# A change to a kernel

A Trainium2 kernel in raw Bass. Each change is traced through the code before it is run; then its result is given, and at the end why.

## The kernel

This version passes the check below. Parts that the changes do not touch are left out, as marked.

~~~python
from contextlib import ExitStack
import concourse.bass as bass
from concourse import mybir
ALU = mybir.AluOpType
ACT = mybir.ActivationFunctionType
AX_X = mybir.AxisListType.X
F32 = mybir.dt.float32
BF16 = mybir.dt.bfloat16
I32 = mybir.dt.int32
U32 = mybir.dt.uint32
P = 128
BIG = 1.0e20
# ... lines 13 to 15 left out
def build_gated_layers(nc, x, ctx_in, g_xattn, g_ffn, w_q, keys, w_tab, Wq, bq, Wk, bk, Wv, bv, Wo, bo,
                       W_router, b_router, W1, b1, W2, b2, out, stage=9):
    NB, NJ, D = x.shape
    NI = ctx_in.shape[1]
    TOK = NB * NJ
    LB = P // NB
    C = 100
    NS = NI // C
    assert NS * C == NI and NS < LB and D == P
    BS = LB * (NJ + NS - 2)
    STEPS = NJ + NS - 1
    PADJ = NS - 1
    JW = NJ + PADJ
    SLOT = C + 1
    PIECE = 500
    NPIECE = NI // PIECE
    SPP = PIECE // C
    TB = 5
    NTB = STEPS // TB
    assert NTB * TB == STEPS
    RING = 4
# ... lines 37 to 40 left out
    NH = 16
    DH = D // NH
    HQ = NH * NJ
# ... lines 44 to 49 stand in the diff
    with ExitStack() as ctx:
        def sb(name, shape, dt=F32):
            return ctx.enter_context(nc.sbuf_tensor(name, shape, dt))
        def sem(name):
            return ctx.enter_context(nc.semaphore(name))
        banks = ctx.enter_context(nc.psum_tensor("banks", [P, 8, 512], F32))
        ps = [banks[:, i, :] for i in range(8)]
        ctxT = sb("ctxT", [P, NB * NI])
        N_DIST, N_NAT, N_JUMP, N_R = NB * BS + P, RING * NS * D, NJ * C, (STEPS + 1) * SLOT
        arena = sb("arena", [P, N_DIST + N_NAT + N_JUMP + N_R])
# ... lines 60 to 64 left out
        N_B = TB * C
        work = sb("work", [P, 10 * N_B + TB * SLOT])
        mring = work[:, 0:2 * N_B]
        dts = work[:, 2 * N_B:4 * N_B]
        wk = [[work[:, (4 + 3 * a + i) * N_B:(5 + 3 * a + i) * N_B] for i in range(3)] for a in range(2)]
        gate = work[:, 10 * N_B:]
        taken = 0
        def later(rows, n, dt=F32):
            nonlocal taken
            words = n if dt == F32 else -(-n // 2)
            ap = work[0:rows, taken:taken + words]
            taken += words
            assert taken <= 10 * N_B + TB * SLOT
            return ap if dt == F32 else ap.bitcast(dt)
        twice1 = sb("twice1", [P, C])
        sq = jump[0:C, 0:NS * D]
        absum = jump[0:C, NS * D:NS * D + 2 * NS * NJ].rearrange("c (a n) -> c a n", a=2)
        dtmp = jump[0:C, NS * D + 2 * NS * NJ:NS * D + 3 * NS * NJ]
# ... lines 83 to 88 stand in the diff
        first = sb("first", [P, NB])
        pidx = sb("pidx", [P, 1], I32)
        lane_i = sb("lane_i", [P, 1], I32)
# ... lines 92 to 94 left out
        rowc2 = sb("rowc2", [C, NS])
        acc = sb("acc", [P, NJ])
        e_last = sb("e_last", [P, 1])
        hops = sb("hops", [P, 2, STEPS + 1])
        shf = sb("shf", [P, STEPS + 1])
        zt = mring[:, 0:NB * (NJ + 1)].rearrange("p (b j) -> p b j", b=NB)
        EB = work[0:C, 6 * N_B:6 * N_B + NB * (NJ + 1)].rearrange("c (b j) -> c b j", b=NB)
        Am = work[0:C, 5 * N_B:5 * N_B + NB * NJ].rearrange("c (a n) -> c a n", a=2)
        Pm = R[0:C, 0:NS * NB // 2 * NJ].rearrange("c (s n) -> c s n", s=NS)
        U = work[:, 8 * N_B:8 * N_B + NB // 2 * D].rearrange("p (t d) -> p t d", d=D)
        g4 = sb("g4", [P, 4])
        gt = sb("gt", [P, 4])
        x_tok = sb("x_tok", [TT, 4, D])
        xT = sb("xT", [P, TOK])
        xc = sb("xc", [P, TOK])
        xsq = sb("xsq", [P, TOK])
        rstd = sb("rstd", [P, TOK])
# ... lines 112 to 114 left out
        pad0 = sb("pad0", [P, 1])
# ... lines 116 to 128 left out
        gath = arena[0:TT, 0:4 * NHK * 2 * D].rearrange("p (t h d) -> p t h d", t=4, h=NHK)
        prod = later(P, NHK * D)
# ... lines 131 to 160 stand in the diff
        Wr = sb("Wr", [P, NE])
        brB = sb("brB", [TT, NE])
# ... lines 163 to 203 left out
        s_jump = sem("jumps_ready")
# ... lines 205 to 210 left out
        s_pm = sem("path_masks_ready")
        s_ex = sem("rows_summed")
# ... lines 213 to 216 left out
        s_out = sem("out_stored")
# ... lines 218 to 223 stand in the diff
        s_foldc = sem("fold_inputs_copied")
# ... lines 225 to 238 left out
        s_w = sem("attention_weights_loaded")
        s_w12 = sem("expert_weights_loaded")
        s_tab = sem("attention_tables_ready")
# ... lines 242 to 251 stand in the diff
        s_nmt = sem("negative_maxima_in_rows")
        s_nmc = sem("negative_maxima_copied")
        s_s2 = sem("column_scores_ready")
# ... lines 255 to 277 left out
        def _(sp):
            sp.dma_start(x_tok[:, :, :], x.rearrange("b j d -> (b j) d").rearrange("(t p) d -> p t d", t=4)
                         ).then_inc(s_x, 16)
            for b in range(NB):
                if b >= RING:
                    sp.wait_ge(s_ct, NPIECE * (b - RING + 1))
# ... lines 284 to 289 stand in the diff
                sp.dma_start(nat[:, b, :, :], ctx_in[b].rearrange("(s c) d -> c s d", c=C)
                             ).then_inc(s_nat2[b], 16)
            sp.wait_ge(s_dt, NTB * TB // DT_STEPS)
            for b in range(RING, NB):
# ... lines 294 to 296 left out
            sp.wait_ge(s_carry, 1)
# ... lines 298 to 301 left out
            sp.wait_ge(s_keyz, 1)
            sp.dma_start(wq_sb[:, :], w_q[:, :]).then_inc(s_keys, 16)
            kv = keys.rearrange("(m a) k p f -> a p k m f", a=2)
            for a in range(2):
# ... lines 306 to 316 stand in the diff
                q, half = 32 * (g % 4), g // 4
                sp.dma_start(WoAB[q:q + r, half, :], Wo[G * g:G * g + r, :]).then_inc(s_w, 16)
                sp.dma_start(bvAB[q:q + r, half:half + 1], bv[G * g:G * g + r].rearrange("(d a) -> d a", a=1)
                             ).then_inc(s_w, 16)
            sp.dma_start(Wr[:, :], W_router[:, :]).then_inc(s_w, 16)
            sp.dma_start(brB[:, :], bass.AP(tensor=b_router.tensor, offset=0, ap=[[0, TT], [1, NE]])
                         ).then_inc(s_w, 16)
# ... lines 324 to 332 stand in the diff
            sp.wait_ge(s_out, 16)
        @block.gpsimd
        def _(pool):
            n = 0
            def done(ins):
                nonlocal n
                n += 1
                ins.then_inc(s_pool, 1)
# ... lines 341 to 349 left out
            done(nc.gpsimd.affine_select(out=ident[:, :], in_=ident[:, :], compare_op=ALU.not_equal, fill=1.0,
                                         base=0, pattern=[[-1, P]], channel_multiplier=1))
            done(nc.gpsimd.affine_select(out=first[:, :], in_=first[:, :], compare_op=ALU.not_equal, fill=1.0,
                                         base=0, pattern=[[-LB, NB]], channel_multiplier=1))
            bv_ = blk[:, :].rearrange("p (b s) -> p b s", s=LB)
            done(nc.gpsimd.affine_select(out=bv_, in_=bv_, compare_op=ALU.is_ge, fill=0.0,
                                         base=0, pattern=[[-LB, NB], [0, LB]], channel_multiplier=1))
            pool.wait_ge(s_pool, n)
            nc.gpsimd.affine_select(out=bv_, in_=bv_, compare_op=ALU.is_ge, fill=0.0,
                                    base=LB - 1, pattern=[[LB, NB], [0, LB]], channel_multiplier=-1
                                    ).then_inc(s_const, 1)
            pool.wait_ge(s_bbe, 1)
            for b in range(NB):
# ... lines 363 to 365 left out
                nc.gpsimd.tensor_tensor(
                    absum[:, b % 2, :].rearrange("c (s j) -> c s j", j=NJ),
                    aa[:, b, :].unsqueeze(2).broadcast_to([C, NS, NJ]),
                    bbB[:, b * NJ:(b + 1) * NJ].unsqueeze(1).broadcast_to([C, NS, NJ]), ALU.add).then_inc(s_ab, 1)
            pool.wait_ge(s_const, 3)
            three = lambda a: a.rearrange("p (t c) -> p t c", c=C)
            def where_to(k):
                pool.wait_ge(s_sgn, k + 1)
# ... lines 374 to 379 stand in the diff
                t = k * TB
                nc.gpsimd.tensor_tensor(three(wk[k % 2][0][:, :]), R_slot(t, TB, 1, C), R_slot(t, TB, 0, C),
                                        ALU.subtract).then_inc(s_jin, 1)
# ... lines 383 to 398 stand in the diff
                    c = t * NHK + h
# ... lines 400 to 461 stand in the diff
            nc.gpsimd.memset(prod[0:NE, :], 0.0).then_inc(s_et, 1)
            pool.wait_ge(s_et, 2)
            nc.gpsimd.affine_select(out=sele, in_=sele, compare_op=ALU.not_equal, fill=1.0, base=0,
                                    pattern=[[-1, NE], [0, P]], channel_multiplier=1).then_inc(s_et, 1)
        @block.scalar
        def _(act):
# ... lines 468 to 474 left out
            nc.scalar.activation(xT[:, :], ps[0][:, 0:TOK], ACT.Copy).then_inc(s_xTe, 1)
# ... lines 476 to 496 left out
            def lane_distances(q):
# ... lines 498 to 500 left out
                nc.scalar.activation(dts[:, (q % 2) * PIECE:(q % 2 + 1) * PIECE], ps[q % 2][:, 0:PIECE],
                                     ACT.Copy).then_inc(s_dtc, 1)
            lane_distances(0)
            lane_distances(1)
            for k in range(NTB):
                if k + 2 < NTB:
                    lane_distances(k + 2)
                h, g = wk[k % 2][0], wk[k % 2][1]
                act.wait_ge(s_jin, 2 * k + 1)
                nc.scalar.activation(h[:, :], h[:, :], ACT.Sign, scale=-1.0).then_inc(s_act, 1)
                act.wait_ge(s_act, 2 * k + 1)
# ... lines 512 to 517 stand in the diff
            nc.scalar.activation(keyT[:, :], ps[7], ACT.Copy).then_inc(s_foldc, 1)
            for half in range(2):
                act.wait_ge(s_ex, half + 1)
                for par in range(2):
                    nc.scalar.activation(U[64 * par:64 * par + NJ, 2 * half:2 * half + 2, :],
                                         ps[6 + half][64 * par:64 * par + NJ, 0:2 * D].rearrange(
                                             "p (t d) -> p t d", d=D), ACT.Copy).then_inc(s_u, 1)
                if half == 0:
                    act.wait_ge(s_fold, 1)
                    nc.scalar.activation(fold[:, :], ps[1], ACT.Copy).then_inc(s_fold_sb, 1)
            def deviation(k):
                act.wait_ge(s_var, k + 1)
                nc.scalar.activation(rstd[:, :], ps[0][:, 0:TOK], ACT.Sqrt, bias=epsc[:, 0:1]).then_inc(s_std, 1)
            deviation(1)
            act.wait_ge(s_xnk, 1)
# ... lines 533 to 539 stand in the diff
                        act.wait_ge(s_vp, n + 1)
                        tail = NI - (NCH - 1) * P if i == NCH // 4 - 1 else P
                        for r, c0, c1 in ((P, 0, 4),) if tail == P else ((P, 0, 3), (tail, 3, 4)):
# ... lines 543 to 571 stand in the diff
                        act.wait_ge(s_ob, b)
                    nc.scalar.activation(Osb[:, 0:3 * NJ], ps[6][:, 0:3 * NJ], ACT.Copy)
                    nc.scalar.activation(Osb[0:32, 3 * NJ:6 * NJ], ps[6][0:32, 3 * NJ:6 * NJ], ACT.Copy)
                    nc.scalar.activation(Osb[32:64, 3 * NJ:4 * NJ], ps[6][32:64, 3 * NJ:4 * NJ], ACT.Copy
                                         ).then_inc(s_oc, 1)
                maxima_rows(0)
                for b in range(NB):
                    for c in range(NCH):
                        g = b * NCH + c
                        rows = min(P, NI - c * P)
                        act.wait_ge(s_s2, g + 1)
# ... lines 583 to 619 left out
        def _(ve):
            n = 0
            def link(ins):
                nonlocal n
                n += 1
                ins.then_inc(s_dve, 1)
                ve.wait_ge(s_dve, n)
# ... lines 627 to 634 left out
            nc.vector.memset(pad0[:, :], 0.0).then_inc(s_const, 1)
            ve.wait_ge(s_pool, 6)
            link(nc.vector.tensor_scalar(lane_i[:, :], pidx[:, :], LB - 1, None, ALU.bitwise_and))
# ... lines 638 to 643 stand in the diff
            link(nc.vector.memset(R[:, 0:SLOT], BIG))
            link(nc.vector.tensor_scalar(R[:, 0:1], lane[:, :], 0.0, BIG, ALU.is_gt, ALU.mult))
            nc.vector.scalar_tensor_tensor(out=twice[:, :], in0=lane[:, 0:1].broadcast_to([P, 2 * C]),
                                           scalar=2.0 * C, in1=twice[:, :], op0=ALU.mult, op1=ALU.add
# ... lines 648 to 652 left out
            def layernorm(k):
                ve.wait_ge(s_mean, k + 1)
                link(nc.vector.tensor_tensor(xc[:, :], xT[:, :], ps[0][:, 0:TOK], ALU.subtract))
                nc.vector.tensor_tensor(xsq[:, :], xc[:, :], xc[:, :], ALU.mult).then_inc(s_cen, 1)
# ... lines 657 to 665 left out
            def d2_of(b):
# ... lines 667 to 670 left out
                for part, (lo, hi) in enumerate(((0, 8), (8, NS))):
                    bank = ps[4 + 2 * (b % 2) + part]
# ... lines 673 to 686 left out
            def memory_layer():
# ... lines 688 to 727 left out
                nc.vector.scalar_tensor_tensor(out=xT[:, :], in0=ps[0][:, 0:TOK], scalar=gt[:, 2:3],
                                               in1=xT[:, :], op0=ALU.mult, op1=ALU.add).then_inc(s_xr, 1)
                ve.wait_ge(s_xr, 2)
# ... lines 731 to 737 stand in the diff
                    nc.vector.tensor_reduce(mx3[:, b % 2, u // NPIECE, u % NPIECE:u % NPIECE + 1],
                                            ps[k % 2][0:2 * NJ, 0:PIECE], AX_X, ALU.max).then_inc(s_mx, 1)
                def split_maxima(b):
                    ve.wait_ge(s_mx, UNITS * (b + 1))
                    if b >= 1:
                        ve.wait_ge(s_nmt, b)
# ... lines 744 to 875 left out
            for j in range(NJ - 1, 0, -1):
                if j < NJ - 1:
# ... lines 878 to 884 stand in the diff
            ve.wait_ge(s_hop, NJ - 1)
            nc.vector.tensor_tensor(zt[:, :, 1:NJ], ps[4][:, 1:NJ].unsqueeze(1).broadcast_to([P, NB, NJ - 1]),
                                    first[:, :].unsqueeze(2).broadcast_to([P, NB, NJ - 1]), ALU.mult)
            nc.vector.tensor_scalar(zt[:, :, NJ:NJ + 1], first[:, :].unsqueeze(2), 2.0 * (NI - 1), None, ALU.mult
                                    ).then_inc(s_z, 1)
# ... lines 890 to 908 stand in the diff
                out=xT[:, :].rearrange("p (t a j) -> p t a j", a=2, j=NJ)[:, :, 0, :],
# ... lines 910 to 919 left out
            nc.vector.memset(pad0[:, :], 0.0).then_inc(s_xr, 1)
# ... lines 921 to 927 left out
        def _(pe):
# ... lines 929 to 972 left out
            for q in range(STEPS // DT_STEPS):
                if q >= 2:
                    pe.wait_ge(s_dtc, q - 1)
                for i in range(DT_STEPS):
                    t = q * DT_STEPS + i
                    src = view(dist[:, :], [[JW - 1, P]], t + PADJ)
                    last = nc.tensor.transpose(ps[q % 2][:, i * C:(i + 1) * C], src, ident[0:C, 0:C])
                last.then_inc(s_dt, 1)
            for j in range(NJ - 1, 0, -1):
# ... lines 982 to 991 stand in the diff
            for c in range(8):
# ... lines 993 to 995 left out
            for half in range(2):
                pe.wait_ge(s_pm, half + 1)
                for i in range(NB // 2):
                    b = half * NB // 2 + i
                    pe.wait_ge(s_nat2[b], 16)
                    par, pair = b % 2, i // 2
                    for s in range(NS):
                        rows = nat[:, b, s, :] if b < RING else \
# ... lines 1004 to 1019 left out
            if stage >= 2:
# ... lines 1021 to 1026 left out
                pe.wait_ge(s_fold_sb, 1)
                for t in range(4):
# ... lines 1029 to 1035 stand in the diff
                            n = b * (NCH // 4) + i
                            if n >= 2:
                                pe.wait_ge(s_vc, n - 1)
                            for k in range(4):
                                c = 4 * i + k
                                rows = min(P, NI - c * P)
                                last = nc.tensor.matmul(ps[4 + n % 2][0:rows, k * D:(k + 1) * D],
# ... lines 1043 to 1055 stand in the diff
                last.then_inc(s_oT, 1)
            if stage >= 3:
                pe.wait_ge(s_xr, 2)
# ... lines 1059 to 1087 stand in the diff
                    rows = min(P, NI - c * P)
                    pe.wait_ge(s_exp, g + 1)
# ... lines 1090 to 1103 left out
                for b in range(NB):
                    pe.wait_ge(s_nmc, b + 1)
                    for c in range(NCH):
                        g = b * NCH + c
# ... lines 1108 to 1120 stand in the diff
                        if b + 1 < NB and c < UNITS // 3:
                            for u in range(3 * c, 3 * c + 3):
                                row_scores(b + 1, u)
                        if c == 3 and b >= 1:
                            pe.wait_ge(s_oc, b)
                            pe.wait_ge(s_nmc, b + 1)
# ... lines 1127 to 1207 left out
~~~

## The check

Each version is built for the chip and then run in the instruction-level simulator with its race detector on. The run must end, and the outputs must be finite and agree with the reference within bounds. A version can fail by a data race, a semaphore race, a deadlock, NaN or inf, wrong values, a read of memory that it has not written, or a refusal by the build. The simulator fills memory that was never written with NaN and refuses most reads of bytes that still belong to an earlier tile.

## Change 1, to the kernel above

~~~diff
--- before.py
+++ after.py
@@ -44,6 +44,9 @@
     NCH = -(-NI // P)
     VW = 6 * (3 * DH + 1)
     UNITS = NH // 2 * NPIECE
+    PRODUCTS = ((0, 0), (0, 1), (0, 2), (1, 0), (1, 1), (2, 0))
+    NPR = len(PRODUCTS) * 2 * DH
+    NKP = NB * NPIECE
     MAXROW_AT = 9
     NE, F = W1.shape[0], W1.shape[2]
     TT = TOK // 4
@@ -83,6 +86,13 @@
         aa = sb("aa", [C, NB, NS])
         bbB = jump[0:C, JQ:JQ + TOK]
         ident = sb("ident", [P, P])
+        Wk_sb = sb("Wk_sb", [P, D])
+        assert (NB - RING) * NS * D + 2 * PIECE <= N_DIST
+        o_kf = (NB - RING) * NS * D
+        kf = arena[:, o_kf:o_kf + 2 * PIECE].rearrange("p (r i) -> p r i", r=2)
+        kq = work[:, 2 * N_B:5 * N_B].bitcast(BF16).rearrange("p (r x i) -> p r x i", r=2, x=3)
+        key_parts = nc.dram_tensor("key_parts", (NB, 3, P, NI), BF16, kind="Internal").ap()
+        query_parts = nc.dram_tensor("query_parts", (3, P, 2 * TOK), BF16, kind="Internal").ap()
         meanw = sb("meanw", [P, P])
         ones = sb("ones", [P, P])
         blk = sb("blk", [P, P])
@@ -131,30 +141,31 @@
         vals = arena[:, o_nat:o_nat + NCH * NB * VW + 32]
         o_att = o_nat + NCH * NB * VW + 32
         Pt = arena[:, o_att:o_att + 2 * HQ].rearrange("p (r n) -> p r n", r=2)
-        Qb = arena[:, o_att + 2 * HQ:o_att + 4 * HQ].rearrange("p (r n) -> p r n", r=2)
-        Wq_sb, Wk_sb, Wv_sb = later(P, D), later(P, D), later(P, D)
+        KP = ctxT[:, :].bitcast(BF16).rearrange("p (r m i) -> p r m i", r=2, m=NH // 2)
+        QP = arena[:, o_att + 2 * HQ:o_att + 6 * HQ].bitcast(BF16).rearrange(
+            "p (m b n) -> p m b n", m=NH // 2, b=NB)
+        Qm = Pt.rearrange("p r n -> p (r n)")[:, 0:2 * TOK]
+        Wq_sb, Wv_sb = later(P, D), later(P, D)
         WoAB = later(P, 2 * D).rearrange("p (a d) -> p a d", a=2)
         bvAB = sb("bvAB", [P, 2])
         cols = sb("cols", [P, 3])
-        hm = sb("hm", [P, NH])
-        QT = later(P, TOK)
+        hm = sb("hm", [P, 2])
+        QS = later(P, 3 * 2 * TOK, BF16).rearrange("p (x n) -> p x n", x=3)
         mx3 = sb("mx3", [2 * NJ, 2, NH // 2, NPIECE])
         nmx = sb("nmx", [2 * NJ, NH // 2])
         npart = sb("npart", [2 * NJ, NH // 2, 3], BF16)
         identb = later(P, P, BF16)
-        NM = later(P, 2 * HQ, BF16).rearrange("p (r n) -> p r n", r=2)
-        ones3 = later(P, P, BF16)
-        Osb = arena[:, o_att + 4 * HQ:o_att + 4 * HQ + 6 * NJ]
-        num = arena[:, o_att + 4 * HQ + 6 * NJ:o_att + 4 * HQ + 12 * NJ]
-        OAB = arena[:, o_att + 4 * HQ + 12 * NJ:o_att + 4 * HQ + 12 * NJ + 2 * TOK].rearrange(
-            "p (a n) -> p a n", a=2)
-        assert o_att + 4 * HQ + 12 * NJ + 2 * TOK <= N_DIST + N_NAT + N_JUMP + N_R
+        Osb = arena[:, o_att + 6 * HQ:o_att + 6 * HQ + 6 * NJ]
+        assert o_att + 6 * HQ + 6 * NJ <= N_DIST + N_NAT + N_JUMP + N_R
+        num = later(P, 6 * NJ)
+        OAB = QS.rearrange("p x n -> p (x n)").bitcast(F32)[:, 0:2 * TOK].rearrange("p (a n) -> p a n", a=2)
         nd = later(P, 4 * NJ).rearrange("p (a n) -> p a n", a=2)
         mk = sb("mk", [P, 6])
         mku = sb("mku", [P, 2])
         sel = later(P, P)
         mk2 = sb("mk2", [P, 6])
         l32 = sb("l32", [P, 1])
+        maxrows = ps[7].bitcast(BF16)[NPR:NPR + 3, 0:HQ].rearrange("p (m n) -> p m n", m=NH // 2)
         W1s = arena[:, 0:NE * F].rearrange("p (e f) -> p e f", e=NE)
         W2s = arena[:, NE * F:2 * NE * F].rearrange("p (u d) -> p u d", d=D)
         assert 2 * NE * F <= N_DIST
@@ -218,6 +229,17 @@
         s_tabs = sem("attention_tables_step")
         s_lane32 = sem("row_of_quarter_ready")
         s_et = sem("expert_tables_step")
+        s_wk = sem("key_weights_loaded")
+        s_kr = sem("first_key_part_taken")
+        s_k2 = sem("second_key_part_ready")
+        s_ks = sem("keys_split")
+        s_kd = [sem("key_parts_stored_even"), sem("key_parts_stored_odd")]
+        s_kpl = [sem("key_parts_loaded_even"), sem("key_parts_loaded_odd")]
+        s_am = sem("path_starts_ready")
+        s_qs = sem("queries_split")
+        s_qd = sem("query_parts_stored")
+        s_qp = sem("query_parts_laid")
+        s_one = sem("ones_rows_ready")
         s_keyz = sem("key_tiles_zeroed")
         s_keys = sem("keys_loaded")
         s_foldT = sem("fold_inputs_transposed")
@@ -242,10 +264,8 @@
         s_vp = sem("values_projected")
         s_vc = sem("values_copied")
         s_kp = sem("keys_projected")
-        s_kc = sem("keys_copied")
+        s_kev = sem("keys_evacuated")
         s_q = sem("queries_projected")
-        s_qt = sem("queries_biased")
-        s_qb = sem("query_blocks_ready")
         s_s1 = sem("row_scores_ready")
         s_mx = sem("row_scores_reduced")
         s_np = sem("negative_maxima_split")
@@ -284,6 +304,9 @@
                     sp.wait_ge(s_sq, b - RING + 1)
                 sp.dma_start(nat[:, b % RING, :, :], ctx_in[b].rearrange("(s c) d -> c s d", c=C)
                              ).then_inc(s_nat[b], 16)
+            sp.dma_start(Wk_sb[:, :], Wk[:, :]).then_inc(s_wk, 16)
+            for i, src in enumerate((bq, bk, bo)):
+                sp.dma_start(cols[:, i:i + 1], src.rearrange("(d a) -> d a", a=1)).then_inc(s_wk, 16)
             for b in range(RING):
                 sp.wait_ge(s_ct, NPIECE * (b + RING + 1))
                 sp.wait_ge(s_sq, b + RING + 1)
@@ -306,11 +329,14 @@
                 for p in range(2):
                     sp.dma_start(keyn[NK * a:NK * (a + 1), 4 * p:4 * p + 4, 64 * a:64 * a + 64], kv[a, p]
                                  ).then_inc(s_keys, 16)
+            for n in range(NKP):
+                sp.wait_ge(s_ks, n + 1)
+                i = n % NPIECE
+                sp.dma_start(key_parts[n // NPIECE, :, :, i * PIECE:(i + 1) * PIECE].rearrange("x p i -> p x i"),
+                             kq[:, n % 2, :, :]).then_inc(s_kd[n % 2], 16)
             sp.wait_ge(s_wz, 1)
-            for dst, src in ((Wq_sb, Wq), (Wk_sb, Wk), (Wv_sb, Wv)):
+            for dst, src in ((Wq_sb, Wq), (Wv_sb, Wv)):
                 sp.dma_start(dst, src[:, :]).then_inc(s_w, 16)
-            for i, src in enumerate((bq, bk, bo)):
-                sp.dma_start(cols[:, i:i + 1], src.rearrange("(d a) -> d a", a=1)).then_inc(s_w, 16)
             G = 3 * DH
             for g in range(6):
                 r = min(G, D - G * g)
@@ -324,9 +350,28 @@
             sp.dma_start(b2s[:, :], b2.rearrange("e d -> d e"), allow_slow_non_contiguous=True).then_inc(s_w, 16)
             sp.dma_start(b1s[:, :], b1.rearrange("e (c p) -> p (e c)", p=P), allow_slow_non_contiguous=True
                          ).then_inc(s_w, 16)
+            def load_key_parts(b):
+                for c, (kx, _) in enumerate(PRODUCTS):
+                    sp.dma_start(KP[2 * DH * c:2 * DH * (c + 1), b % 2, :, :],
+                                 key_parts[b, kx].rearrange("(m r) i -> r m i", r=2 * DH)
+                                 ).then_inc(s_kpl[b % 2], 16)
+            for par in range(2):
+                sp.wait_ge(s_kd[par], 16 * NKP // 2)
+            sp.wait_ge(s_vc, NCH // 4 * NB)
+            for b in range(2):
+                load_key_parts(b)
+            sp.wait_ge(s_qs, 1)
+            sp.dma_start(query_parts.rearrange("x p n -> p x n"), QS).then_inc(s_qd, 16)
+            sp.wait_ge(s_qd, 16)
+            for c, (_, qx) in enumerate(PRODUCTS):
+                sp.dma_start(QP[2 * DH * c:2 * DH * (c + 1), :, :, :].rearrange("r m b n -> r m (b n)"),
+                             query_parts[qx].rearrange("(m r) n -> r m n", r=2 * DH)).then_inc(s_qp, 16)
             sp.wait_ge(s_otok, 4)
             sp.dma_start(W1s, W1.rearrange("e d f -> d e f")).then_inc(s_w12, 16)
             sp.dma_start(W2s, W2.rearrange("e (c p) d -> p (e c) d", p=P)).then_inc(s_w12, 16)
+            for b in range(2, NB):
+                sp.wait_ge(s_s2, NCH * (b - 1))
+                load_key_parts(b)
             sp.wait_ge(s_fc, 1)
             sp.dma_start(out.rearrange("b j d -> (b j) d").rearrange("(t p) d -> p t d", t=4),
                          x_tok[:, :, :]).then_inc(s_out, 16)
@@ -374,6 +419,8 @@
                 nc.gpsimd.tensor_tensor(three(wk[k % 2][2][:, :]), view(twice1[:, :], [[0, TB], [1, C]]),
                                         three(wk[k % 2][0][:, :]), ALU.add).then_inc(s_where, 1)
             for k in range(NTB):
+                if k >= 1:
+                    where_to(k - 1)
                 pool.wait_ge(s_scan, TB * (k + 1))
                 if k >= 2:
                     pool.wait_ge(s_jump, k - 1)
@@ -383,16 +430,58 @@
                 nc.gpsimd.tensor_tensor(
                     three(wk[k % 2][1][:, :]), R_slot(t + 1, TB, 0, C),
                     three(mring[:, (k % 2) * TB * C:(k % 2 + 1) * TB * C]), ALU.subtract).then_inc(s_jin, 1)
-                if k >= 1:
-                    where_to(k - 1)
             where_to(NTB - 1)
             pool.wait_ge(s_desk, 16 * LB)
             nc.gpsimd.memset(keyn, 0.0).then_inc(s_keyz, 1)
+            for n in range(NKP):
+                pool.wait_ge(s_kev, n + 1)
+                nc.gpsimd.tensor_tensor(kf[:, n % 2, :], kf[:, n % 2, :], kq[:, n % 2, 0, :], ALU.subtract
+                                        ).then_inc(s_kr, 1)
+                pool.wait_ge(s_k2, n + 1)
+                nc.gpsimd.tensor_tensor(kq[:, n % 2, 2, :], kf[:, n % 2, :], kq[:, n % 2, 1, :], ALU.subtract
+                                        ).then_inc(s_ks, 1)
+            s_t = s_tabs
+            done2 = lambda ins: ins.then_inc(s_t, 1)
+            pool.wait_ge(s_lane32, 1)
+            for i in range(3):
+                for half in range(2):
+                    done2(nc.gpsimd.tensor_scalar(mk[:, 3 * half + i:3 * half + i + 1], l32[:, :], float(DH * i), None,
+                                                  ALU.is_ge))
+                    done2(nc.gpsimd.tensor_scalar(mk2[:, 3 * half + i:3 * half + i + 1], l32[:, :],
+                                                  float(DH * (i + 1)), None, ALU.is_lt))
+            pool.wait_ge(s_t, 12)
+            done2(nc.gpsimd.tensor_tensor(mk[:, :], mk[:, :], mk2[:, :], ALU.mult))
+            pool.wait_ge(s_t, 13)
+            done2(nc.gpsimd.memset(mk[32:64, 4:6], 0.0))
+            done2(nc.gpsimd.memset(mk[64:P, 3:6], 0.0))
+            pool.wait_ge(s_t, 15)
+            done2(nc.gpsimd.tensor_tensor(mku[:, :], mk[:, 0:6:3], mk[:, 1:6:3], ALU.add))
+            pool.wait_ge(s_t, 16)
+            done2(nc.gpsimd.tensor_tensor(mku[:, :], mku[:, :], mk[:, 2:6:3], ALU.add))
+            pool.wait_ge(s_t, 17)
+            done2(nc.gpsimd.tensor_scalar(mku[:, :], mku[:, :], -1.0, 1.0, ALU.mult, ALU.add))
+            done2(nc.gpsimd.memset(bvAB[:, :], 0.0))
             pool.wait_ge(s_uT, 1)
+            for par in range(2):
+                pool.wait_ge(s_kd[par], 16 * NKP // 2)
             nc.gpsimd.iota(kiota, [[0, 2 * NHK], [1, NK]], base=-NK, channel_multiplier=0,
                            allow_small_or_imprecise_dtypes=True)
-            nc.gpsimd.memset(bvAB[:, :], 0.0)
+            pool.wait_ge(s_t, 19)
             nc.gpsimd.memset(WoAB, 0.0).then_inc(s_wz, 1)
+            vt = vals[:, 0:NCH * NB * VW].rearrange("p (c g w) -> p c g w", g=6, w=3 * DH + 1)
+            done2(nc.gpsimd.memset(vt[:, :, 5, DH:3 * DH], 0.0))
+            done2(nc.gpsimd.memset(vt[:, :, :, 3 * DH], 1.0))
+            done2(nc.gpsimd.memset(vals[:, NCH * NB * VW:], 0.0))
+            done2(nc.gpsimd.memset(vt[:, NCH - 1::NCH, 0, 0:7], 0.0))
+            done2(nc.gpsimd.memset(Osb, 0.0))
+            done2(nc.gpsimd.memset(sel, 0.0))
+            done2(nc.gpsimd.memset(identb, 0.0))
+            pool.wait_ge(s_t, 26)
+            selv = sel.rearrange("p (t m) -> p t m", m=32)
+            done2(nc.gpsimd.affine_select(out=selv, in_=selv, compare_op=ALU.not_equal, fill=1.0, base=-3 * DH,
+                                          pattern=[[-32, 4], [0, 32]], channel_multiplier=1))
+            done2(nc.gpsimd.affine_select(out=identb, in_=identb, compare_op=ALU.not_equal, fill=1.0, base=0,
+                                          pattern=[[-1, P]], channel_multiplier=1))
             for t in range(4):
                 pool.wait_ge(s_idx, 1)
                 for h in range(NHK):
@@ -400,62 +489,8 @@
                     nc.gpsimd.indirect_dma_start(
                         out=gath[:, t, h, :], out_offset=None, in_=w_tab[:, :],
                         in_offset=bass.IndirectOffsetOnAxis(ap=idx[:, c:c + 1], axis=0)).then_inc(s_gath[t], 16)
-            n = 0
-            s_t = s_tabs
-            done2 = lambda ins: ins.then_inc(s_t, 1)
-            done2(nc.gpsimd.memset(hm[:, :], 1.0))
-            done2(nc.gpsimd.memset(mk[:, :], 1.0))
-            done2(nc.gpsimd.memset(sel, 0.0))
-            done2(nc.gpsimd.memset(ones3, 0.0))
-            done2(nc.gpsimd.memset(NM, 0.0))
-            done2(nc.gpsimd.memset(identb, 0.0))
-            pool.wait_ge(s_t, 6)
-            done2(nc.gpsimd.affine_select(out=hm[:, :], in_=hm[:, :], compare_op=ALU.is_ge, fill=0.0, base=0,
-                                          pattern=[[-DH, NH]], channel_multiplier=1))
-            selv = sel.rearrange("p (t m) -> p t m", m=32)
-            done2(nc.gpsimd.affine_select(out=selv, in_=selv, compare_op=ALU.not_equal, fill=1.0, base=-3 * DH,
-                                          pattern=[[-32, 4], [0, 32]], channel_multiplier=1))
-            done2(nc.gpsimd.affine_select(out=identb, in_=identb, compare_op=ALU.not_equal, fill=1.0, base=0,
-                                          pattern=[[-1, P]], channel_multiplier=1))
-            done2(nc.gpsimd.memset(ones3[0:3, :], 1.0))
-            pool.wait_ge(s_t, 10)
-            done2(nc.gpsimd.affine_select(out=hm[:, :], in_=hm[:, :], compare_op=ALU.is_ge, fill=0.0, base=DH - 1,
-                                          pattern=[[DH, NH]], channel_multiplier=-1))
-            pool.wait_ge(s_t, 11)
-            pool.wait_ge(s_lane32, 1)
-            for i in range(3):
-                for half in range(2):
-                    done2(nc.gpsimd.tensor_scalar(mk[:, 3 * half + i:3 * half + i + 1], l32[:, :], float(DH * i), None,
-                                                  ALU.is_ge))
-                    done2(nc.gpsimd.tensor_scalar(mk2[:, 3 * half + i:3 * half + i + 1], l32[:, :],
-                                                  float(DH * (i + 1)), None, ALU.is_lt))
-            pool.wait_ge(s_t, 23)
-            done2(nc.gpsimd.tensor_tensor(mk[:, :], mk[:, :], mk2[:, :], ALU.mult))
-            pool.wait_ge(s_t, 24)
-            done2(nc.gpsimd.memset(mk[32:64, 4:6], 0.0))
-            done2(nc.gpsimd.memset(mk[64:P, 3:6], 0.0))
-            pool.wait_ge(s_t, 26)
-            done2(nc.gpsimd.tensor_tensor(mku[:, :], mk[:, 0:6:3], mk[:, 1:6:3], ALU.add))
-            pool.wait_ge(s_t, 27)
-            done2(nc.gpsimd.tensor_tensor(mku[:, :], mku[:, :], mk[:, 2:6:3], ALU.add))
-            pool.wait_ge(s_t, 28)
-            done2(nc.gpsimd.tensor_scalar(mku[:, :], mku[:, :], -1.0, 1.0, ALU.mult, ALU.add))
-            pool.wait_ge(s_ex, 2)
-            vt = vals[:, 0:NCH * NB * VW].rearrange("p (c g w) -> p c g w", g=6, w=3 * DH + 1)
-            done2(nc.gpsimd.memset(vt[:, :, 5, DH:3 * DH], 0.0))
-            done2(nc.gpsimd.memset(vt[:, :, :, 3 * DH], 1.0))
-            done2(nc.gpsimd.memset(vals[:, NCH * NB * VW:], 0.0))
-            done2(nc.gpsimd.memset(Osb, 0.0))
-            done2(nc.gpsimd.memset(vt[:, NCH - 1::NCH, 0, 0:7], 0.0))
-            pool.wait_ge(s_t, 34)
-            for b in range(NB):
-                pool.wait_ge(s_qt, 1)
-                if b >= 2:
-                    pool.wait_ge(s_s2, NCH * (b - 1))
-                nc.gpsimd.tensor_tensor(
-                    Qb[:, b % 2, :].rearrange("p (h q) -> p h q", q=NJ),
-                    QT[:, b * NJ:(b + 1) * NJ].unsqueeze(1).broadcast_to([P, NH, NJ]),
-                    hm[:, :].unsqueeze(2).broadcast_to([P, NH, NJ]), ALU.mult).then_inc(s_qb, 1)
+            pool.wait_ge(s_vc, NCH // 4 * NB)
+            nc.gpsimd.memset(ctxT[NPR:NPR + 3, :], 1.0 + 0x3F80 / 2.0 ** 23).then_inc(s_one, 1)
             pool.wait_ge(s_otok, 4)
             nc.gpsimd.iota(eiota[:, :, :], [[0, 4], [1, NE]], base=-NE, channel_multiplier=0,
                            allow_small_or_imprecise_dtypes=True).then_inc(s_et, 1)
@@ -512,6 +547,22 @@
                 nc.scalar.activation(h[:, :], h[:, :], ACT.Relu).then_inc(s_sgn, 1)
                 act.wait_ge(s_jin, 2 * k + 2)
                 nc.scalar.activation(g[:, :], g[:, :], ACT.Copy, scale=1.0e14, bias=1.0).then_inc(s_act, 1)
+            act.wait_ge(s_jump, NTB)
+            act.wait_ge(s_wk, 16 * 4)
+            for n in range(NKP + 1):
+                if n < NKP:
+                    act.wait_ge(s_kp, n + 1)
+                    if n >= 2:
+                        act.wait_ge(s_ks, n - 1)
+                        act.wait_ge(s_kd[n % 2], 16 * (n // 2))
+                    nc.scalar.activation(kf[:, n % 2, :], ps[1 + n % 3][:, 0:PIECE], ACT.Identity,
+                                         bias=cols[:, 1:2])
+                    nc.scalar.activation(kq[:, n % 2, 0, :], ps[1 + n % 3][:, 0:PIECE], ACT.Identity,
+                                         bias=cols[:, 1:2]).then_inc(s_kev, 1)
+                if n >= 1:
+                    act.wait_ge(s_kr, n)
+                    nc.scalar.activation(kq[:, (n - 1) % 2, 1, :], kf[:, (n - 1) % 2, :], ACT.Copy
+                                         ).then_inc(s_k2, 1)
             act.wait_ge(s_foldT, 1)
             nc.scalar.activation(wqT[:, 0:FOLD // 2], ps[1], ACT.Copy)
             nc.scalar.activation(wqT[:, FOLD // 2:], ps[2], ACT.Copy)
@@ -533,7 +584,7 @@
             nc.scalar.activation(x_tok[:, :, :], ps[4][0:TT, :].rearrange("p (t d) -> p t d", d=D), ACT.Copy
                                  ).then_inc(s_xnc, 1)
             if stage >= 3:
-                act.wait_ge(s_tabs, 34)
+                act.wait_ge(s_tabs, 26)
                 for b in range(NB):
                     for i in range(NCH // 4):
                         n = b * (NCH // 4) + i
@@ -543,29 +594,19 @@
                             dst = vals[0:r, (b * NCH + 4 * i + c0) * VW:(b * NCH + 4 * i + c1) * VW].rearrange(
                                 "p (c g w) -> p c g w", g=6, w=3 * DH + 1)
                             src = ps[4 + n % 2][0:r, c0 * D:c1 * D].rearrange("p (c d) -> p c d", d=D)
-                            for k in range(c1 - c0):
-                                nc.scalar.activation(dst[:, k, 0:5, 0:3 * DH],
-                                                     src[:, k, 0:15 * DH].rearrange("p (g w) -> p g w", g=5),
-                                                     ACT.Copy)
+                            nc.scalar.activation(dst[:, :, 0:5, 0:3 * DH],
+                                                 src[:, :, 0:15 * DH].rearrange("p c (g w) -> p c g w", g=5),
+                                                 ACT.Copy)
                             last = nc.scalar.activation(dst[:, :, 5, 0:DH], src[:, :, 15 * DH:], ACT.Copy)
                         last.then_inc(s_vc, 1)
-                    for i in range(NPIECE):
-                        n = b * NPIECE + i
-                        act.wait_ge(s_kp, n + 1)
-                        nc.scalar.activation(ctxT[:, b * NI + i * PIECE:b * NI + (i + 1) * PIECE],
-                                             ps[6 + n % 2][:, 0:PIECE], ACT.Identity, bias=cols[:, 1:2]
-                                             ).then_inc(s_kc, 1)
             for t in range(4):
                 act.wait_ge(s_hcol, t + 1)
                 nc.scalar.activation(hcol[:, t, :], hcol[:, t, :], ACT.Gelu).then_inc(s_gelu, 1)
             if stage >= 3:
                 deviation(2)
                 def maxima_rows(b):
-                    for half in range(2):
-                        act.wait_ge(s_nmt, b + 1)
-                        last = nc.scalar.activation(NM[0:3, b % 2, half * HQ // 2:(half + 1) * HQ // 2],
-                                                    ps[7][32 * half:32 * half + 3, 0:HQ // 2], ACT.Copy)
-                    last.then_inc(s_nmc, 1)
+                    act.wait_ge(s_nmt, b + 1)
+                    nc.scalar.activation(QP[NPR:NPR + 3, :, b, :], maxrows, ACT.Copy).then_inc(s_nmc, 1)
                 def head_sums(b):
                     act.wait_ge(s_pv, NCH * (b + 1))
                     if b >= 1:
@@ -638,6 +679,11 @@
             link(nc.vector.tensor_copy(lane[:, :], lane_i[:, :]))
             link(nc.vector.tensor_scalar(lane_i[:, :], pidx[:, :], 31, None, ALU.bitwise_and))
             nc.vector.tensor_copy(l32[:, :], lane_i[:, :]).then_inc(s_lane32, 1)
+            ve.wait_ge(s_lane32, 1)
+            link(nc.vector.tensor_scalar(lane_i[:, :], pidx[:, :], DH, None, ALU.bitwise_and))
+            link(nc.vector.tensor_copy(hm[:, 0:1], lane_i[:, :]))
+            link(nc.vector.tensor_scalar(hm[:, 1:2], hm[:, 0:1], 0.0, None, ALU.is_gt))
+            link(nc.vector.tensor_scalar(hm[:, 0:1], hm[:, 1:2], 0.0, None, ALU.is_equal))
             for i in range(4):
                 nc.vector.tensor_scalar(lmask[:, i:i + 1], lane[:, :], float(1 << i), None, ALU.is_ge)
             nc.vector.memset(view(gate[:, :], [[SLOT, TB], [1, 1]]), 0.0)
@@ -731,7 +777,14 @@
             def attention_layer():
                 layernorm(2)
                 ve.wait_ge(s_q, 1)
-                nc.vector.tensor_scalar(QT, ps[1][:, 0:TOK], cols[:, 0:1], None, ALU.add).then_inc(s_qt, 1)
+                q4 = Qm.rearrange("p (b a q) -> p b a q", b=NB, a=2)
+                q1 = ps[1][:, 0:TOK].rearrange("p (b q) -> p b q", q=NJ)
+                nc.vector.tensor_scalar(q4[:, :, 0, :], q1, cols[:, 0:1], hm[:, 0:1], ALU.add, ALU.mult)
+                link(nc.vector.tensor_scalar(q4[:, :, 1, :], q1, cols[:, 0:1], hm[:, 1:2], ALU.add, ALU.mult))
+                link(nc.vector.tensor_copy(QS[:, 0, :], Qm))
+                link(nc.vector.tensor_tensor(Qm, Qm, QS[:, 0, :], ALU.subtract))
+                link(nc.vector.tensor_copy(QS[:, 1, :], Qm))
+                nc.vector.tensor_tensor(QS[:, 2, :], Qm, QS[:, 1, :], ALU.subtract).then_inc(s_qs, 1)
                 def reduce_scores(b, u):
                     k = b * UNITS + u
                     ve.wait_ge(s_s1, k + 1)
@@ -878,7 +931,7 @@
                     ve.wait_ge(s_hop, NJ - 1 - j)
                 e = e_last[:, 0:1] if j == NJ - 1 else ps[4][:, j + 1:j + 2]
                 nc.vector.scalar_tensor_tensor(
-                    out=wk[0][0][:, 0:2 * C].rearrange("p (c k) -> p c k", k=2),
+                    out=mring[:, 6 * C:8 * C].rearrange("p (c k) -> p c k", k=2),
                     in0=twice[:, :].rearrange("p (c k) -> p c k", k=2), scalar=e,
                     in1=view(jump[:, :], [[1, C], [0, 2]], j * C),
                     op0=ALU.is_equal, op1=ALU.mult, accum_out=acc[:, j:j + 1]).then_inc(s_hit, 1)
@@ -890,19 +943,26 @@
             ve.wait_ge(s_eb, 1)
             link(nc.vector.tensor_copy(EB[:, :, :], ps[5][0:C, 0:NB * (NJ + 1)].rearrange(
                 "c (b j) -> c b j", b=NB)))
-            for half in range(2):
-                if half:
+            def path_starts(i):
+                half, s = i // NS, i % NS
+                nc.vector.tensor_scalar(
+                    Am[:, i % 2, :].rearrange("c (b j) -> c b j", j=NJ),
+                    EB[:, half * NB // 2:(half + 1) * NB // 2, 0:NJ], rowc2[:, s:s + 1], None, ALU.is_le
+                    ).then_inc(s_am, 1)
+            path_starts(0)
+            for i in range(2 * NS):
+                half, s = i // NS, i % NS
+                if i + 1 < 2 * NS:
+                    path_starts(i + 1)
+                if i == NS:
                     ve.wait_ge(s_ex, 1)
-                for s in range(NS):
-                    eb = EB[:, half * NB // 2:(half + 1) * NB // 2, :]
-                    if s >= 2:
-                        pass
-                    a = Am[:, s % 2, :].rearrange("c (b j) -> c b j", j=NJ)
-                    link(nc.vector.tensor_scalar(a, eb[:, :, 0:NJ], rowc2[:, s:s + 1], None, ALU.is_le))
-                    last = nc.vector.scalar_tensor_tensor(
-                        out=Pm[:, s, :].rearrange("c (b j) -> c b j", j=NJ), in0=eb[:, :, 1:NJ + 1],
-                        scalar=rowc2[:, s:s + 1], in1=a, op0=ALU.is_ge, op1=ALU.mult)
-                last.then_inc(s_pm, 1)
+                ve.wait_ge(s_am, i + 1)
+                last = nc.vector.scalar_tensor_tensor(
+                    out=Pm[:, s, :].rearrange("c (b j) -> c b j", j=NJ),
+                    in0=EB[:, half * NB // 2:(half + 1) * NB // 2, 1:NJ + 1], scalar=rowc2[:, s:s + 1],
+                    in1=Am[:, i % 2, :].rearrange("c (b j) -> c b j", j=NJ), op0=ALU.is_ge, op1=ALU.mult)
+                if s == NS - 1:
+                    last.then_inc(s_pm, 1)
             ve.wait_ge(s_uT, 1)
             ve.wait_ge(s_gate, 1)
             nc.vector.scalar_tensor_tensor(
@@ -982,10 +1042,25 @@
                 pe.wait_ge(s_hit, NJ - j)
                 nc.tensor.matmul(ps[4][:, j:j + 1], blk[:, :], acc[:, j:j + 1], start=True, stop=True
                                  ).then_inc(s_hop, 1)
+                i = NJ - 1 - j
+                if i == 0:
+                    pe.wait_ge(s_wk, 16 * 4)
+                if i < 2 * NKP:
+                    n, part = i // 2, i % 2
+                    if n >= 3 and part == 0:
+                        pe.wait_ge(s_kev, n - 2)
+                    w = PIECE // 2
+                    ins = nc.tensor.matmul(ps[1 + n % 3][:, part * w:(part + 1) * w], Wk_sb[:, :],
+                                           ctxT[:, n * PIECE + part * w:n * PIECE + (part + 1) * w],
+                                           start=True, stop=True)
+                    if part == 1:
+                        ins.then_inc(s_kp, 1)
+            assert 2 * NKP <= NJ - 1
             pe.wait_ge(s_z, 1)
             nc.tensor.matmul(ps[5][0:C, 0:NB * (NJ + 1)], ones[:, 0:C],
                              zt[:, :, :].rearrange("p b j -> p (b j)"), start=True, stop=True).then_inc(s_eb, 1)
             pe.wait_ge(s_keys, 16 * 5)
+            pe.wait_ge(s_kev, NKP)
             for c in range(8):
                 nc.tensor.transpose(ps[1 + c // 4][:, (c % 4) * P:(c % 4 + 1) * P], wq_sb[:, c * P:(c + 1) * P],
                                     ident[:, :])
@@ -1029,7 +1104,7 @@
                     nc.tensor.matmul(ps[t][0:TT, :], xnT[:, t * TT:(t + 1) * TT], fold[:, :],
                                      start=True, stop=True).then_inc(s_sim, 1)
                 if stage >= 3:
-                    pe.wait_ge(s_w, 16 * 22)
+                    pe.wait_ge(s_w, 16 * 18)
                     pe.wait_ge(s_xnc, 1)
                     for b in range(NB):
                         for i in range(NCH // 4):
@@ -1043,13 +1118,6 @@
                                                         ctxT[:, b * NI + c * P:b * NI + c * P + rows], Wv_sb,
                                                         start=True, stop=True)
                             last.then_inc(s_vp, 1)
-                        for i in range(NPIECE):
-                            n = b * NPIECE + i
-                            if n >= 2:
-                                pe.wait_ge(s_kc, n - 1)
-                            nc.tensor.matmul(ps[6 + n % 2][:, 0:PIECE], Wk_sb,
-                                             ctxT[:, b * NI + i * PIECE:b * NI + (i + 1) * PIECE],
-                                             start=True, stop=True).then_inc(s_kp, 1)
                 pe.wait_ge(s_otok, 4)
                 for t in range(4):
                     last = nc.tensor.transpose(ps[0][:, t * TT:(t + 1) * TT], x_tok[:, t, :], ident[0:TT, 0:TT])
@@ -1059,29 +1127,26 @@
                 layernorm_sums(2)
                 pe.wait_ge(s_xn, 3)
                 nc.tensor.matmul(ps[1][:, 0:TOK], Wq_sb, xnT[:, :], start=True, stop=True).then_inc(s_q, 1)
-                pe.wait_ge(s_kc, NPIECE * NB)
-                pe.wait_ge(s_vc, NCH // 4 * NB)
-                pe.wait_ge(s_qt, 1)
-                pe.wait_ge(s_tabs, 34)
+                pe.wait_ge(s_qp, 16 * len(PRODUCTS))
+                pe.wait_ge(s_one, 1)
+                pe.wait_ge(s_tabs, 28)
                 def row_scores(b, u):
                     k = b * UNITS + u
                     if u == 0:
-                        pe.wait_ge(s_qb, b + 1)
+                        pe.wait_ge(s_kpl[b % 2], 16 * len(PRODUCTS) * (b // 2 + 1))
                     if k >= 2:
                         pe.wait_ge(s_mx, k - 1)
                     nc.tensor.matmul(ps[k % 2][0:2 * NJ, 0:PIECE],
-                                     Qb[:, b % 2, (u // NPIECE) * 2 * NJ:(u // NPIECE + 1) * 2 * NJ],
-                                     ctxT[:, b * NI + (u % NPIECE) * PIECE:b * NI + (u % NPIECE + 1) * PIECE],
+                                     QP[0:NPR, u // NPIECE, b, :],
+                                     KP[0:NPR, b % 2, u // NPIECE, (u % NPIECE) * PIECE:(u % NPIECE + 1) * PIECE],
                                      start=True, stop=True).then_inc(s_s1, 1)
                 def maxima_to_rows(b):
                     pe.wait_ge(s_np, b + 1)
                     if b >= 2:
                         pe.wait_ge(s_ob, b - 1)
                     for pair in range(NH // 2):
-                        half, i = pair // (NH // 4), pair % (NH // 4)
-                        last = nc.tensor.matmul(ps[7][32 * half:32 * half + 3, i * 2 * NJ:(i + 1) * 2 * NJ],
-                                                npart[:, pair, :], identb[0:2 * NJ, 0:2 * NJ],
-                                                start=True, stop=True)
+                        last = nc.tensor.transpose(maxrows[:, pair, :], npart[:, pair, :],
+                                                   identb[0:2 * NJ, 0:2 * NJ])
                     last.then_inc(s_nmt, 1)
                 def weigh_values(g):
                     b, c = g // NCH, g % NCH
@@ -1108,13 +1173,12 @@
                         rows = min(P, NI - c * P)
                         if g >= 2:
                             pe.wait_ge(s_exp, g - 1)
-                        for half in range(2):
-                            dst = ps[2 + 2 * (g % 2) + half][0:rows, 0:HQ // 2]
-                            cut = slice(half * HQ // 2, (half + 1) * HQ // 2)
-                            nc.tensor.matmul(dst, ctxT[:, b * NI + c * P:b * NI + c * P + rows], Qb[:, b % 2, cut],
-                                             start=True, stop=False)
-                            last = nc.tensor.matmul(dst, ones3[:, 0:rows], NM[:, b % 2, cut],
-                                                    start=False, stop=True)
+                        for m in range(NH // 2):
+                            bank = ps[2 + 2 * (g % 2) + m // (NH // 4)]
+                            o = m % (NH // 4) * 2 * NJ
+                            last = nc.tensor.matmul(bank[0:rows, o:o + 2 * NJ],
+                                                    KP[0:NPR + 3, b % 2, m, c * P:c * P + rows],
+                                                    QP[0:NPR + 3, m, b, :], start=True, stop=True)
                         last.then_inc(s_s2, 1)
                         if g >= 1:
                             weigh_values(g - 1)
~~~

### Trace

1. The hunks in order.
 - Constants: PRODUCTS, NPR, NKP.
 - Buffers: `Wk_sb`, `kf`, `kq`, DRAM `key_parts` and `query_parts`; `KP` over `ctxT`; `QP`, `Qm`, `QS`, `hm`, `num`, `OAB`, `maxrows`.
 - Semaphores: new `s_wk` to `s_one`, and `s_kev`.
 - SP: early Wk/bias loads, part stores, part loads.
 - Pool: `where_to` moved; key split; tables earlier; ones rows.
 - Scalar: key evacuation, merged value copies, one maxima copy.
 - Vector: `hm`, query split, hop output moved, `path_starts`.
 - PE: key projection among the hops, six-product scores, transposed maxima.

2. Shapes. `lmask` over 4 bits suggests LB=16, so NB=8. `3*c..3*c+3` under UNITS//3 fits NPIECE=3: NI=1500, NS=15, NCH=12, DH=8, NPR=96, NKP=24. The new `2 * NKP <= NJ - 1` needs NJ>=49, STEPS a multiple of 5 gives 51, 56 or 61, and `(NB - RING)*NS*D + 2*PIECE` = 8680 <= N_DIST = 128(NJ+13)+128 leaves 56 or 61. NJ=56 is used below: TOK=448, HQ=896. The input shapes are not printed.

3. Arena and work. If o_nat equals N_DIST=8960, o_att=23392, plus 6*896 plus 336 = 29104, under 29411. `later` changes from 384+256+448+64+896+64 = 2112 words to 256+256+1344+64+336 = 2256 for the changed items, +144; an earlier taking is left out, so that total cannot be formed. SBUF grows only by about 456 bytes.

4. Does `kq` (work 1000:2500) hit live data? It covers dts and `wk[0][0]`. Scalar waits `s_jump` NTB and `s_kp` 1, the latter sent by PE after `s_hit`. The hop output now goes to `mring[600:800]`; zt uses 0:456, Am starts at 2500, EB at 3000, U at 4000. No overlap. `kf` at 7680:8680 lies above the nat reload, which ends at 7680, and dist has been transposed by then.

5. Does the moved `where_to(k-1)` overwrite a slot? For k=4 it writes `wk[1][2]`, last read by jump 1. Iteration 3 waited `s_jump` 2, so jumps 0 and 1 are done. The `s_sgn` 4 it needs comes from `s_jin` 7, sent in iteration 3. No cycle.

6. Key pipeline. n=0: PE writes ps[1] in two 250-column parts and sends `s_kp`; Scalar writes `kf[0]` and `kq[0,0]`, `s_kev`=1; Pool subtracts, `s_kr`=1; Scalar rounds part 1, `s_k2`=1; Pool writes part 2, `s_ks`=1; SP stores. At n=2 Scalar waits `s_ks`>=1 and `s_kd[0]`>=16: slot 0 is split and stored. At n=23 it waits `s_ks` 22 and `s_kd[1]` 16*11, stores 1 to 21. One store per parity is in flight, so 16-increments never mix. PE at n=3 waits `s_kev` 1 before reusing ps[1]; at the end it waits `s_kev` 24 before the fold transposes. The second part's start flag clears bits, not data, by the Trainium skill's PSUM page, and nothing accumulates here.

7. Can this chain close on itself? Pool enters after `s_desk`, SP after `s_keyz`. The deskew lines 298 to 301 are left out; they follow `s_carry`, and the printed code shows no dependence of theirs on a hop. PE's 48 parts fit in 55 hops.

8. Who frees `kq` for later tiles? Pool waits both `s_kd` at 16*12 before kiota and before `s_wz`. Wq, Wv and WoAB loads follow `s_wz`. First Vector writes of memory-layer scratch are in left-out lines, as are the homes of that scratch, so nothing printed shows a conflict there.

9. Counts on `s_tabs`: 12 compares, 13, memsets 15, 16, 17, then mku and bvAB 19, seven memsets 26, two selects 28. Waits 12, 13, 15, 16, 17, 19, 26 and PE's 28 match. `mk` needs no memset, since all six columns are written by the compares. `s_w`: 2 + 12 + 2 + 2 = 18, where 22 was 3+3+12+2+2. The vals memsets now follow `s_uT` rather than gathers; nat's readers end at `s_ex`, before U is transposed. Other hidden residents of that region cannot be judged.

10. Bias and masks. `cols` is covered by `s_wk` 64, waited by Scalar and PE; Vector inherits it through `s_q`. `hm[:,1]` is (p & 8) > 0 and `hm[:,0]` its complement, which matches p = 16m + r with head 2m for r<8. lane_i is rewritten only after `s_lane32` 1. The in-place Qm chain is linked, and ends at `s_qs`.

11. Query layout. Qm is (b a q), 8*2*56 = 896 columns. `query_parts` regrouped as r m n lands in QP (m, b, n=112), 7168 bf16 in 3584 words. Rows 16c hold qx for product c and KP rows 16c hold kx, so the contraction sums six products; the dropped ones are near fp32 rounding. SP waits `s_qd` 16 before reading DRAM, and PE waits `s_qp` 96.

12. KP over ctxT: 2*8*1500 bf16 = 24000 = 12000 words. Is ctxT still read? Value matmuls finish before `s_vc` 24, which SP and Pool wait; key matmuls precede `s_kd`. The memset 1.0 + 0x3F80/2^23 has bits 0x3F803F80, two bf16 ones, on partitions 96:99, which the DMAs on 0:96 never touch. PE waits `s_one`.

13. Reloads. Load 2 waits `s_s2` 12, after all batch 0 reads of slot 0, row scores included, by PE order. Row scores of batch 2 run during batch 1 and wait `s_kpl[0]` 192. Load 7 waits `s_s2` 72, batches 0 to 5, and batch 7 rows run during batch 6. No cycle, and full six-DMA totals are awaited.

14. Maxima. The transpose takes [112,3] bf16 to [3,112] bf16 at partition 96, a legal column tile start (0/32/64/96). Each run is 112 elements from a 224-byte multiple, so the two-slot words the PSUM page warns of are aligned. Scalar copies [3,8,112] to `QP[96:99, :, b, :]`; PE waits `s_nmc` b+1. Column scores: K=99, output ends at 448 within the bank, eight disjoint ranges.

15. Value copies now have three free dims (c, 5, 24) as written on both sides, strides 150, 25, 1 on the destination, plus the partition dim: four pairs, the layout's size. The tail copy has c of length 1.

16. Does `path_starts(i+1)` destroy Am still in use? It writes the slot stt i-1 read, earlier on the same strict FIFO queue. The read of slot i waits `s_am` i+1. Pm's second half waits `s_ex` 1 at i=15. OAB over QS: QS was read by the store before `s_qd`, far earlier than any output sum.

17. No fault follows from the printed lines. The riskiest new access is the KP load over ctxT, closed by `sp.wait_ge(s_vc, NCH // 4 * NB)` and the `s_kd` waits; what remains is hidden scratch around `kq` and vals. The version is expected to pass.

Verdict before the run: it passes the check (chance of passing: 76 in 100).

### Result

The version failed with a data race.

~~~text
RaceCondition: Single-core race (core 0)
WRITE(work) without proper synchronization with prior op READ(work) which is DVE instruction #404, but this WRITE is only synchronized with DVE instructions through #402.
Prior Instruction I-2315 : DVE TensorScalarPtr wait:S[path_starts_ready]>=1 out=[dt.float32@arena_set+22240:[[29411, 100], [1, 224]]] in=[dt.float32@work_set+3001:[[5505, 100], [57, 4], [1, 56]], dt.float32@rowc2_set:[[15, 100], [1, 1]], dt.float32@work_set+2500:[[5505, 100], [1, 224]]] op0=AluOpType.is_ge reverse0=False op1=AluOpType.mult reverse1=False apply_transpose=False is_tensor_scalar_addr=False is_scalar_tensor_tensor=True is_tensor_tensor_scan=False negate_second_output=False 
Current Instruction I-2316 : DVE TensorScalarPtr out=[dt.float32@work_set+2500:[[5505, 100], [1, 224]]] in=[dt.float32@work_set+3000:[[5505, 100], [57, 4], [1, 56]], dt.float32@rowc2_set+2:[[15, 100], [1, 1]]] op0=AluOpType.is_le reverse0=False op1=AluOpType.bypass reverse1=False apply_transpose=False is_tensor_scalar_addr=False is_scalar_tensor_tensor=False is_tensor_tensor_scan=False negate_second_output=False  update:S[path_starts_ready]++1
~~~

## Trying a fix

DVE #404 is the prior read: `wait:S[path_starts_ready]>=1`, scalar `rowc2_set`, input work+2500, so the product for i=0. The current write is `path_starts(2)`, scalar `rowc2_set+2`, same 224 words at work+2500, since 2 % 2 = 0. The latest wait, for 1, covers only `path_starts(0)`, #402; #403 is `path_starts(1)`. Step 16 took queue order for completion of the read. The call `path_starts(i + 1)` ahead of product i set this off: it follows product i-1, its slot's reader, directly, whereas the old `link` covered that reader. The wait for i at iteration i-1 covers work through `path_starts(i - 1)`, hence products through i-3. So reuse must be four apart. Four bf16 slots take the same 448 words; a wait before every write would give up the overlap sought.

~~~diff
--- before.py
+++ after.py
@@ -110,5 +110,5 @@
         zt = mring[:, 0:NB * (NJ + 1)].rearrange("p (b j) -> p b j", b=NB)
         EB = work[0:C, 6 * N_B:6 * N_B + NB * (NJ + 1)].rearrange("c (b j) -> c b j", b=NB)
-        Am = work[0:C, 5 * N_B:5 * N_B + NB * NJ].rearrange("c (a n) -> c a n", a=2)
+        Am = work[0:C, 5 * N_B:5 * N_B + NB * NJ].bitcast(BF16).rearrange("c (a n) -> c a n", a=4)
         Pm = R[0:C, 0:NS * NB // 2 * NJ].rearrange("c (s n) -> c s n", s=NS)
         U = work[:, 8 * N_B:8 * N_B + NB // 2 * D].rearrange("p (t d) -> p t d", d=D)
@@ -947,5 +947,5 @@
                 half, s = i // NS, i % NS
                 nc.vector.tensor_scalar(
-                    Am[:, i % 2, :].rearrange("c (b j) -> c b j", j=NJ),
+                    Am[:, i % 4, :].rearrange("c (b j) -> c b j", j=NJ),
                     EB[:, half * NB // 2:(half + 1) * NB // 2, 0:NJ], rowc2[:, s:s + 1], None, ALU.is_le
                     ).then_inc(s_am, 1)
@@ -961,5 +961,5 @@
                     out=Pm[:, s, :].rearrange("c (b j) -> c b j", j=NJ),
                     in0=EB[:, half * NB // 2:(half + 1) * NB // 2, 1:NJ + 1], scalar=rowc2[:, s:s + 1],
-                    in1=Am[:, i % 2, :].rearrange("c (b j) -> c b j", j=NJ), op0=ALU.is_ge, op1=ALU.mult)
+                    in1=Am[:, i % 4, :].rearrange("c (b j) -> c b j", j=NJ), op0=ALU.is_ge, op1=ALU.mult)
                 if s == NS - 1:
                     last.then_inc(s_pm, 1)
~~~

At iteration i the slot of `path_starts(i + 1)` was last read by product i-3, which stands before `path_starts(i - 1)`, already awaited by `s_am` i. Zeros and ones are exact in bf16, and 4 * 224 halves fill 448 words, still below `EB` at 3000. New risks are the mixed operand dtypes and a left-out use of `Am`; a larger one is a later fault in the attention layer, which the run had not reached when it stopped. Chance of passing: 69 in 100.

The patched version failed with a data race.

~~~text
RaceCondition: Serialization hazard (Pool instruction with Q7 core 6 writing SBUF partitions 96-111 then Pool instruction with Q7 core 0 writing SBUF partitions 96-111): the earlier instruction is Pool instruction #144 and engine Pool is only synchronized with Pool instructions through #142 when the current instruction issues; two Q7 cores both reading, or both writing, the same 16 SBUF partitions at the same time can corrupt data and hang the Pool engine (seen on trn2 hardware). Make the Pool engine wait for the earlier instruction's completion before it issues the current one.
Earlier instruction:
[cut]
~~~

### A second try, on top of the first

The `work` race no longer shows; one it hid does. A Pool instruction with core 0 writing partitions 96-111 starts at partition 96, which among printed lines only the `ctxT[NPR:NPR + 3, :]` memset does, NPR being 96; the cut message names neither instruction. Before it, `pool.wait_ge(s_t, 26)` covers the seven memsets, then the selects into `selv` and `identb`, counts 27 and 28, go unwaited. That fits completion through #142 and earlier #144, the `identb` select, whose core 6 writes 96-111. The waits on `s_idx` and `s_vc` do not cover it. The change added this memset. The reverse pair follows: `eiota`, likely on 112 partitions from 0, has core 6 write them while core 0 may still fill `ctxT`; `s_otok` does not count that memset. Pool must wait on both sides of it.

~~~diff
--- before.py
+++ after.py
@@ -491,5 +491,7 @@
                         in_offset=bass.IndirectOffsetOnAxis(ap=idx[:, c:c + 1], axis=0)).then_inc(s_gath[t], 16)
             pool.wait_ge(s_vc, NCH // 4 * NB)
+            pool.wait_ge(s_t, 28)
             nc.gpsimd.memset(ctxT[NPR:NPR + 3, :], 1.0 + 0x3F80 / 2.0 ** 23).then_inc(s_one, 1)
+            pool.wait_ge(s_one, 1)
             pool.wait_ge(s_otok, 4)
             nc.gpsimd.iota(eiota[:, :, :], [[0, 4], [1, NE]], base=-NE, channel_multiplier=0,
~~~

All 28 increments of `s_tabs` stand ahead of the first wait on Pool's queue, and `s_one` is raised by the memset itself, so neither wait can deadlock. The first closes the pair with the select, the second the pair with `eiota`. The `mk` memsets from 32 and 64 write disjoint partitions and are waited on both sides. Left over are the reloads into `KP`, the transposed maxima and numerical agreement, none of them shown as reached yet. Chance of passing: 71 in 100.

The patched version passed the check.

The run passes with both patches; no chip run was made. Four bf16 slots cure the slot reuse, and the wait for 28 on `s_t` closes the write pair that the second message reports; key split and double-buffered loads stay. That this pair is the `identb` select and the `ctxT` memset is inferred from the printed lines, since the message is cut. Nothing tested alone the second wait, on `s_one`, which rests on a guess at the left-out shape of `eiota`. "So reuse must be four apart" holds only for waits on `s_am`; a count of the readers would permit fewer.

## Why change 1 failed

By the message's rule, issue order on the Vector engine did not make this write after a read safe; a completion wait or an explicit drain has to cover the reader. Before the change the `link(...)` on the path start in between gave one in time, and at the turn from the first half to the second `ve.wait_ge(s_ex, 1)` did.

Whether a chip would be harmed by this is not run and not settled. The Trainium skill's VectorE page reports stale data, measured on trn2, for a same-engine read after a write with no semaphore between them; the pair here is a write after a read.

The second fault has its own rule, from the second message: two Q7 cores may not both read, or both write, the same 16 partitions at once; the harm is seen on trn2 hardware. Cores are counted from an operand's start partition, so a Pool instruction with another start can reach the same 16 partitions through another core. Where it does, and both instructions read them or both write them, it needs a wait for the earlier one to complete.

The trace in hindsight. Step 16 reached the exact pair and closed it wrongly: "It writes the slot stt i-1 read, earlier on the same strict FIFO queue." Issue order was taken for completion order, and the only wait examined there for `Am`, `s_am` i+1, counts its writers.

Running the loop by hand for i=0 and i=1, and listing what the removed `link(nc.vector.tensor_scalar(a, ...))` had waited for, would have shown it. The kernel's own habit of linking dependent Vector instructions was a further sign.

Step 9 checked that the counts on `s_tabs` match, and noted that PE waits for 28. It did not ask what Pool itself had waited for before its next write with a different start partition. Step 12 named partitions 96:99 and compared them with the DMAs only, not with the Pool instruction ahead in the queue.

Step 17 ranked the KP load as riskiest, though the double-buffered `Am` had the weaker protection. Its "No fault follows from the printed lines" was false, and so was the verdict of a pass.

To carry over. When a change software-pipelines a same-engine loop over rotating slots and drops per-instruction waits, find for each slot reuse a semaphore wait or an explicit drain that covers the last reader's completion, not just its issue or the earlier writer's completion. When it adds a Pool instruction with a new start partition, look at the Pool instructions before and after it in which another core reads, or writes, the same 16 partitions as it does, and check that a completion wait or an explicit drain stands between each of them and the new one.
